# A change to a kernel

A Trainium2 kernel in raw Bass for eight cores. Each change is traced through the code before it is run; then its result is given, and at the end why.

## The inputs

From the reference program:

~~~python
kernel_name = 'mk_sandwich_d1_jaxref_1024_da26eb'
def setup_inputs(seed: int = 0):
    np.random.seed(seed)
    _w = jnp.asarray
    def _L0_attn_setup():
        import jax, jax.numpy as jnp
        import numpy as np
        import math
        EMB = 1024
        HEADS = 16
        W_STD = 0.02
        key = jax.random.key(seed)
        kx, kk, kq, kv, ku = jax.random.split(key, 5)
        b, t, e = (2, 2048, EMB)
        x = jax.random.normal(kx, (b, t, e), dtype=jnp.float32)
        Wk = jax.random.normal(kk, (e, e), dtype=jnp.float32) * W_STD
        Wq = jax.random.normal(kq, (e, e), dtype=jnp.float32) * W_STD
        lim = 1.0 / math.sqrt(e)
        Wv = jax.random.uniform(kv, (e, e), dtype=jnp.float32, minval=-lim, maxval=lim)
        Wu = jax.random.uniform(ku, (e, e), dtype=jnp.float32, minval=-lim, maxval=lim)
        bu = jnp.zeros((e,), dtype=jnp.float32)
        return {'x': x, 'Wk': Wk, 'Wq': Wq, 'Wv': Wv, 'Wu': Wu, 'bu': bu}
    _L0_attn_in = _L0_attn_setup()
    def _L0_ffn_setup():
        import jax, jax.numpy as jnp
        import numpy as np
        R = 64
        key = jax.random.key(seed)
        k1, k2, k3 = jax.random.split(key, 3)
        B, S, D_IN, D_OUT = (8, 4096, 1024, 1024)
        x = jax.random.normal(k1, (B, S, D_IN), dtype=jnp.float32)
        weight = jax.random.normal(k2, (D_OUT, D_IN), dtype=jnp.float32) * (1.0 / np.sqrt(D_IN))
        disha = jax.random.normal(k3, (R, D_OUT), dtype=jnp.float32) * 0.01
        return {'x': x, 'weight': weight, 'disha': disha}
    _L0_ffn_in = _L0_ffn_setup()
    _d = {
        "L0_attn_x": _L0_attn_in["x"],
        "L0_attn_Wk": _L0_attn_in["Wk"],
        "L0_attn_Wq": _L0_attn_in["Wq"],
        "L0_attn_Wv": _L0_attn_in["Wv"],
        "L0_attn_Wu": _L0_attn_in["Wu"],
        "L0_attn_bu": _L0_attn_in["bu"],
        "L0_ffn_weight": _L0_ffn_in["weight"],
        "L0_ffn_disha": _L0_ffn_in["disha"],
    }
    _x0 = _d["L0_attn_x"]
    _d["L0_attn_x"] = jax.random.normal(jax.random.fold_in(jax.random.key(seed), 1), (16, 2048, 1024), dtype=_x0.dtype)
    del _x0
    return _d
~~~

## The kernel

This version passes the check below. Parts that the changes do not touch are left out, as marked.

~~~python
import contextlib
import numpy as np
import ml_dtypes
import concourse.bass as bass
import concourse.mybir as mybir
from concourse.bass_utils import run_bass_kernel_spmd
F32 = mybir.dt.float32
BF16 = mybir.dt.bfloat16
AF = mybir.ActivationFunctionType
ALU = mybir.AluOpType
NB = 2
T = 2048
D = 1024
NTC = 16
NDC = 8
NFC = 8
NW = 4
NUN = NB * NW * NFC
NST = 16
NG = NUN * NST
NGL = NG - NFC * NST
NIT = NB * NTC
QR = 10
EPS = 1e-5
SCALE = 0.125
class Chain:
    def __init__(self, eng, sem):
        self.eng, self.sem, self.n = eng, sem, 0
    def tick(self, inst):
        inst.then_inc(self.sem, 1)
        self.n += 1
    def wait(self):
        self.eng.wait_ge(self.sem, self.n)
class Timetable:
    def __init__(self):
        self.order = []
        self.at = {}
        self.fill = [[] for _ in range(NG)]
        self.head = [[] for _ in range(4)]
        self.tail = []
        self.done = {}
        self.ends = [-9, -9]
        self.due = []
        for n in range(NG // 8 - 1):
            if n % 2 or 8 * n >= NGL:
                self.due.append((8 * n + 10, [("A", n)]))
        for tc in range(NTC):
            self.due.append((self.ln_step(tc) + 12, [("L", tc, 0), ("L", tc, 1)]))
        self.due.sort()
        for c in range(4):
            self.head[c] = [("K", 0, 0, c)]
            if c < 2:
                self.head[c] += [("Q", 0, c, 0)]
            self.head[c] += [("V", 0, 0, 2 * c), ("V", 0, 0, 2 * c + 1)]
            for g in self.head[c]:
                self.enter(g)
        for b in range(NB):
            for w in range(NW):
                self.window(b, w)
        n0 = NIT - 2
        self.tail = [("A", NG // 8 - 1), ("Y", n0, 0), ("Y", n0, 1), ("Y", n0 + 1, 0),
                     ("Y", n0 + 1, 1)]
        for g in self.tail:
            self.enter(g)
        self.services()
    def enter(self, g):
        self.at[g] = len(self.order)
        self.order.append(g)
    @staticmethod
    def step(s):
        if s < NGL:
            u, st = divmod(s, NST)
            return u, st // 8, st % 8
        sub, k = divmod(s - NGL, NST * NFC // 2)
        return NUN - NFC + k // 8, sub, k % 8
    @staticmethod
    def parts(g):
        if g[0] == "gap":
            return g[1]
        if g[0] == "K":
            return NDC - g[2]
        if g[0] == "Q":
            return g[3] + 1
        if g[0] == "A":
            return 2 if 8 * g[1] >= NGL else 4
        if g[0] in ("X", "L"):
            return 4
        return 16 if g[0] == "V" else 8
    @staticmethod
    def weight(g):
        return {"V": 0.5, "X": 0.28, "L": 0.28, "A": 0.28}.get(g[0], 1.0)
    def lay(self, groups, s0, s1):
        def attempt(rate):
            t, ends, due, out = float(s0), list(self.ends), list(self.due), []
            todo = list(groups)
            while todo or (due and due[0][0] < s1):
                if due and due[0][0] <= t:
                    now = due.pop(0)[1]
                elif todo:
                    now = [todo.pop(0)]
                else:
                    t = max(t, due[0][0])
                    continue
                for g in now:
                    if g[0] == "gap":
                        t += g[1]
                        continue
                    t = max(t, ends[-2] + 2)
                    n = self.parts(g)
                    took = max(n * self.weight(g) / rate, 1.0)
                    run = {}
                    for i in range(n):
                        run.setdefault(int(t + i * took / n), []).append(i)
                    out.append((g, run))
                    t += took
                    ends = [ends[-1], max(run)]
            return t, ends, due, out
        lo, hi = 0.5, 40.0
        for _ in range(30):
            mid = (lo + hi) / 2
            if attempt(mid)[0] > s1:
                lo = mid
            else:
                hi = mid
        _, self.ends, self.due, out = attempt(hi)
        for g, run in out:
            self.enter(g)
            for s, i in run.items():
                self.fill[s].append((g, i[0], i[-1] + 1))
            self.done[g] = max(run)
    @staticmethod
    def ln_step(tc):
        return NFC * NST * (1 + tc // 7) + 4 + 18 * (tc % 7)
    def window(self, b, w):
        wi = b * NW + w
        s0 = wi * NFC * NST
        y = [[("Y", (wi - 1) * 4 + t, h) for h in range(2)] for t in range(4)]
        x = [[("X", (wi - 1) * 4 + t, h) for h in range(2)] for t in range(4)]
        f = [[("F", (wi - 1) * 4 + t, h) for h in range(2)] for t in range(4)]
        if w == 0:
            late = [y[0], y[1] + x[0], f[0], y[2] + x[1], f[1], y[3] + x[2], f[2] + x[3],
                    [("gap", 2)] + f[3]]
            for fc in range(NFC):
                g = [("Q", b, 1, 0)] if b and fc == 0 else []
                if fc < 7:
                    g += [("K", b, fc + 1, q) for q in range(4)]
                    g += [("Q", b, 0, fc + 1), ("Q", b, 1, fc + 1)]
                p = fc // 2 + 1
                if p < 4:
                    g += [("V", b, p, 4 * (fc % 2) + i) for i in range(4)]
                if wi:
                    g += late[fc]
                lead = 5 if wi == 0 and fc == 0 else 0
                self.lay(g, s0 + fc * NST + lead, s0 + (fc + 1) * NST - 1)
        elif w < 3:
            q = [("Q", b, w + 1, fc) for fc in range(NFC)]
            self.due += [(s0 + 16 * fc - 15, [q[fc]]) for fc in range(2, NFC)]
            self.due.sort()
            self.lay([q[0], q[1]], s0, s0 + 14)
            gap = ("gap", 2)
            self.lay([*y[0], *y[1], gap, *x[0], gap, *f[0], *y[2], *x[1], gap, *f[1], *y[3], *x[2],
                      gap, *f[2], *x[3], gap, *f[3]], s0 + 15, s0 + 127)
        elif b + 1 < NB:
            gap = ("gap", 2)
            self.lay([], s0, s0 + 14)
            self.lay([*y[0], *y[1], *x[0], gap, *f[0], *y[2], *x[1], gap, *f[1], *y[3], *x[2], gap,
                      *f[2]], s0 + 15, s0 + 94)
            self.lay([*x[3]] + [("K", b + 1, 0, i) for i in range(4)] + [*f[3], ("Q", b + 1, 0, 0)]
                     + [("V", b + 1, 0, i) for i in range(8)], s0 + 94, s0 + 126)
        else:
            gap = ("gap", 2)
            n = NIT - 4
            self.lay([], s0, s0 + 14)
            yl, xl, fl = [[[(k, n + i, h) for h in range(2)] for i in range(2)] for k in "YXF"]
            self.lay([*y[0], *y[1], gap, *x[0], gap, *f[0], *y[2], *x[1], gap, *f[1], *y[3]],
                     s0 + 15, s0 + 73)
            self.lay([*x[2], gap, *f[2], *yl[0], *x[3], gap, *f[3], *yl[1], *xl[0], gap,
                      *fl[0], ("gap", 4), *xl[1], gap, *fl[1]], s0 + 74, s0 + 126)
    def services(self):
        self.dve = [[] for _ in range(NG + len(self.tail) + 1)]
        self.sp = [[] for _ in range(NG + len(self.tail) + 1)]
        self.pool = [[] for _ in range(NG + len(self.tail) + 1)]
        self.wq_order = [(b, w, fc) for b in range(NB) for w in (0, 2, 3) for fc in range(NFC)]
        chain = []
        cost = {"ev": 0.75, "norm": 0.65, "mk": 0.25, "mq": 0.25, "weff": 0.75, "La": 0.7, "Lb": 1.2, "Lc": 0.9,
                "Ya": 0.7, "Yb": 1.2, "Yc": 1.5, "Yd": 0.7, "Ye": 1.2, "Yf": 0.9, "Fa": 0.7, "Fb": 1.2,
                "Fc": 1.2, "Fd": 1.4}
        def put(s, it):
            self.sp[s].append(it)
        def drain(s, upto=None, most=1):
            while chain and (most > 0 or upto in chain):
                it = chain.pop(0)
                most -= cost[it[0]]
                self.dve[s].append(it)
                if it[0] in ("Lb", "Yb", "Ye", "Fb"):
                    self.pool[s].append(("rs", it[0], it[1]))
                if it[0] == "Fd":
                    put(min(s + 1, max(s, NG)), ("out", it[1]))
                    if it[1] + 2 < NIT:
                        put(min(s + 5, max(s, NG)), ("xo", it[1] + 2))
                elif it[0] == "Lc":
                    if it[1] + 1 < NTC:
                        put(s + 1, ("xl", it[1] + 1))
        def after(g, s):
            if g[0] == "V":
                self.dve[s].append(("ev", g))
                if g[3] == 7 and (g[2] + 2 < 4 or g[1] + 1 < NB):
                    nb, np_ = (g[1], g[2] + 2) if g[2] + 2 < 4 else (g[1] + 1, g[2] - 2)
                    self.pool[s].append(("wv", nb, np_))
            elif g[0] == "K":
                self.dve[s].append(("ev", g))
                if g[3] == 3:
                    nb, nf = (g[1], g[2] + 2) if g[2] + 2 < 8 else (g[1] + 1, g[2] - 6)
                    if nb < NB:
                        self.pool[s].append(("wk", nb, nf))
                        mask.append((s + 6, ("mk", nb, nf)))
            elif g[0] == "Q":
                self.dve[s].append(("ev", g))
                if g[2]:
                    i = self.wq_order.index((g[1], 0 if g[2] == 1 else g[2], g[3])) + 2
                    if i < len(self.wq_order):
                        self.pool[s].append(("wq", i))
                        mask.append((s + 6, ("mq", i)))
            elif g[0] == "Y":
                drain(s, ("Yc", g[1] - 1), 0)
                self.dve[s].append(("ev", g))
                chain.extend([("Ya", g[1])] if g[2] == 0 else
                             [(i, g[1]) for i in ("Yb", "Yc", "Yd", "Ye", "Yf")])
                if g[2] == 1:
                    if (g[1] + 2) // 4 == g[1] // 4 and g[1] + 2 < NIT - 2:
                        put(s + 1 if s < NG else s, ("ao", g[1] + 2))
            elif g[0] == "A":
                self.dve[s].append(("ev", g))
                u, sub, _ = self.step(8 * g[1])
                if not (8 * g[1] >= NGL and sub):
                    put(s + 1 if s < NG else s, ("ob", g[1]))
                if u % NFC == NFC - 1 and not (8 * g[1] >= NGL and sub):
                    n = u // NFC * 4 + (2 * sub if 8 * g[1] >= NGL else 0)
                    put(s + 3 if s < NG else s, ("ao", n))
                    put(s + 3 if s < NG else s, ("ao", n + 1))
            elif g[0] == "X":
                self.dve[s].append(("ev", g))
            elif g[0] == "L":
                self.dve[s].append(("ev", g))
                if g[2] == 1:
                    put(s + 1, ("ls", g[1]))
            else:
                drain(s, ("Fd", g[1] - 1), 0)
                self.dve[s].append(("ev", g))
                chain.extend([("Fa", g[1])] if g[2] == 0 else
                             [("Fb", g[1]), ("Fc", g[1]), ("Fd", g[1])])
        mask = [(0, ("mk", 0, 1)), (0, ("mq", 1)), (7, ("mk", 0, 2)), (7, ("mq", 2))]
        room = 0.0
        self.pool[0] = [("wk", 0, 2), ("wq", 2), ("wv", 0, 2)]
        for s in range(NG):
# ... lines 256 to 259 left out
                self.dve[s].append(("norm", s // 8))
            if 8 <= s < 72 and s % 4 == 0:
                self.pool[s].append(("wu" if s < 40 else "wf", (s - 8) // 4 % 8))
            if wi == 0 and fc == 7 and st < 8:
                chain.append(("weff", st))
            if wi == 1 and k == 0:
                self.sp[s].append(("xo", 0))
                self.sp[s].append(("xo", 1))
            if wi == 0 and k == 120:
                self.sp[s].append(("xl", 0))
            if 1 <= wi <= 3 and s in [self.ln_step(tc) for tc in range(NTC)]:
                tc = [self.ln_step(tc) for tc in range(NTC)].index(s)
                chain[:0] = [("La", tc), ("Lb", tc), ("Lc", tc)]
            if wi == 3 and k % 5 == 0 and k // 5 < NTC:
                put(s + 8, ("lt", k // 5))
            while mask and mask[0][0] <= s:
                self.dve[s].append(mask.pop(0)[1])
            for g, _, hi in self.fill[s]:
                if hi == self.parts(g):
                    after(g, s)
            room = min(room, 0.5) + (1.5 if k < 112 and wi % NW == 0 else 1.1 if s >= NGL else 1.0)
            had = len(self.dve[s])
            room -= sum(cost[it[0]] for it in self.dve[s])
            drain(s, None, room)
# ... lines 284 to 293 left out
        for items in self.pool:
# ... lines 295 to 297 left out
def build_nc():
    tt = Timetable()
    nc = bass.Bass("TRN2", target_bir_lowering=False)
    x_d = nc.dram_tensor("x", [NB, T, D], F32, kind="ExternalInput").ap()
    w_d = {k: nc.dram_tensor(k, [D, D], F32, kind="ExternalInput").ap()
           for k in ("wk", "wq", "wu", "wf")}
    w_d["wv"] = nc.dram_tensor("wv", [512, 2048], F32, kind="ExternalInput").ap()
    bu_d = nc.dram_tensor("bu", [1, D], F32, kind="ExternalInput").ap()
    disha_d = nc.dram_tensor("disha", [64, D], F32, kind="ExternalInput").ap()
    mku_d = nc.dram_tensor("mku", [128, 128], BF16, kind="ExternalInput").ap()
    mkl_d = nc.dram_tensor("mkl", [128, 128], BF16, kind="ExternalInput").ap()
    ln_d = nc.dram_tensor("ln_b", [T, D], BF16).ap()
    o_d = nc.dram_tensor("o_b", [2, D, 512], BF16).ap()
    out_d = nc.dram_tensor("out", [NB, T, D], F32, kind="ExternalOutput").ap()
    es = contextlib.ExitStack()
    def sb(name, shape, dt):
        return es.enter_context(nc.sbuf_tensor(name, shape, dt))
    def pst(name, n):
        return es.enter_context(nc.psum_tensor(name, [128, n], F32))
    def sem(name):
        return es.enter_context(nc.semaphore(name))
# ... lines 319 to 328 left out
    ob = [sb(f"ob{j}", [128, 512], BF16) for j in range(2)]
# ... lines 330 to 344 left out
    def fam(pfx):
        t = sb(pfx, [128, 2 * 18], F32)
        return [dict(st=t[:, 18 * j:18 * j + 12], mv=t[:, 18 * j + 12:18 * j + 14],
                     mean=t[:, 18 * j + 12:18 * j + 13], var=t[:, 18 * j + 13:18 * j + 14],
                     rstd=t[:, 18 * j + 14:18 * j + 15], nb=t[:, 18 * j + 15:18 * j + 16],
                     ve=t[:, 18 * j + 16:18 * j + 17], nm=t[:, 18 * j + 17:18 * j + 18])
                for j in range(2)]
# ... lines 352 to 362 left out
    m_wk, m_wq, d2_rdy, weff = sem("m_wk"), sem("m_wq"), sem("d2_rdy"), sem("weff")
    ld_x = [sem(f"ld_x{j}") for j in range(4)]
    ln1_st, ln1a, ln1b = sem("ln1_st"), sem("ln1a"), sem("ln1b")
    idn_v, tr_mm, tr_ev = sem("idn_v"), sem("tr_mm"), sem("tr_ev")
    st_ln = sem("st_ln")
    ln_ld1 = sem("ln_ld1")
    ones_v = sem("ones_v")
    s_mm, p_exp, av_mm, nrm = sem("s_mm"), sem("p_exp"), sem("av_mm"), sem("nrm")
    f_mm, f_ev = sem("f_mm"), sem("f_ev")
    st_ob = [sem(f"st_ob{j}") for j in range(2)]
# ... lines 373 to 380 left out
    def sync_program(e):
        def lnx_dst(tc):
            return lnxt[:].rearrange("p (dc t) -> p dc t", dc=NDC)[:, :, tc * 128:(tc + 1) * 128]
# ... lines 384 to 395 left out
        for s in range(NG + len(tt.tail) + 1):
            for it in tt.sp[s]:
                if it[0] == "ao":
                    n = it[1]
                    wi, t = divmod(n, 4)
                    if n == 0:
                        e.wait_ge(weff, 8)
                    if n >= 2:
                        e.wait_ge(f_mm, tt.at[("Y", n - 2, 1)] + 1)
                    done = 64 * (wi + 1) if wi < NB * NW - 1 else 64 * (wi + 1 + t // 2)
                    e.wait_ge(st_ob[0], done)
                    e.wait_ge(st_ob[1], done)
                    e.dma_start(aot[n % 2][:].rearrange("p (ec q) -> p ec q", ec=NDC),
                                o_d[wi % 2].rearrange("(ec p) q -> p ec q", p=128)
                                [:, :, t * 128:(t + 1) * 128]).then_inc(ld_ao[n % 2], 16)
                elif it[0] == "ob":
                    n = it[1]
                    k = a_order.index(n)
                    u, sub, _ = tt.step(8 * n)
                    wi, fc = divmod(u, NFC)
                    q0, nq = (2 * sub, 2) if 8 * n >= NGL else (0, 4)
                    e.wait_ge(f_ev, tt.at[("A", n)] + 1)
                    if fc == 0 and wi >= 2:
                        e.wait_ge(f_mm, tt.at[("Y", (wi - 2) * 4 + 3, 1)] + 1)
                    e.dma_start(o_d[wi % 2, fc * 128:(fc + 1) * 128, q0 * 128:(q0 + nq) * 128],
                                obt[k % 2][:, 0:nq * 128]).then_inc(st_ob[k % 2], 16)
                elif it[0] == "out":
                    n = it[1]
# ... lines 424 to 426 left out
                elif it[0] == "ls":
                    tc = it[1]
                    e.wait_ge(f_ev, tt.at[("L", tc, 1)] + 1)
                    e.dma_start(ln_d[tc * 128:(tc + 1) * 128, :], lnt[:]).then_inc(st_ln, 16)
                elif it[0] == "xo":
                    n = it[1]
                    if n < 2:
                        e.wait_ge(ln1a, NTC)
                    else:
                        e.wait_ge(st_out[n % 2], 16 * (n // 2))
                    e.dma_start(xt[n % 2][:], x_d[n // NTC, (n % NTC) * 128:(n % NTC + 1) * 128, :]
                                ).then_inc(ld_x[n % 2], 16)
                elif it[0] == "xl":
                    tc = it[1]
                    if tc == 0:
                        e.wait_ge(ln1a, NTC)
                    else:
                        e.wait_ge(ln1b, tc)
                    e.dma_start(xt[2][:], x_d[1, tc * 128:(tc + 1) * 128, :]).then_inc(ld_x[2], 16)
                else:
                    tc = it[1]
                    e.wait_ge(st_ln, 16 * (tc + 1))
                    if tc == 0:
                        e.wait_ge(f_mm, tt.at[("Q", 0, 3, 7)] + 1)
                    e.dma_start(lnx_dst(tc), ln_d[tc * 128:(tc + 1) * 128, :]
                                .rearrange("p (dc t) -> p dc t", dc=NDC)).then_inc(ln_ld1, 16)
        for j in range(2):
            e.wait_ge(st_out[j], 16 * NIT // 2)
    def pe_program(e):
        def s_step(s):
            u, sub, j = tt.step(s)
            b, w, fc = u // 32, (u // 8) % 4, u % 8
            ps = psS[s % 2]
            if u == 0 and sub == 0:
                e.wait_ge(f_ev, max(tt.at[("Q", 0, 0, 0)], tt.at[("K", 0, 0, (2 * j + 1) // 4)]) + 1)
            elif sub == 0 and j == 0:
                e.wait_ge(f_ev, max(tt.at[("Q", b, w, fc)], tt.at[("K", b, fc, 3)]) + 1)
            if s >= 2:
                e.wait_ge(p_exp, s - 1)
            q0 = (u % QR) * 512 + sub * 256
            for i in range(2):
                k0 = fc * T + (2 * j + i) * 128
                e.matmul(ps[:, i * 256:(i + 1) * 256], kfm[0:64, k0:k0 + 128],
                         qf[0:64, q0:q0 + 256], start=(i == 0), stop=True,
                         tile_position=(0, 0), skip_group_check=True)
                m = e.matmul(ps[:, 512 + i * 256:512 + (i + 1) * 256], kfm[64:128, k0:k0 + 128],
                             qf[64:128, q0:q0 + 256], start=(i == 0), stop=True,
                             tile_position=(64, 0), skip_group_check=True)
            m.then_inc(s_mm, 1)
        def av_step(s):
            u, sub, j = tt.step(s)
            b, w, fc = u // 32, (u // 8) % 4, u % 8
            n = s // 8
            ps, p = psO[n % 2], pt[s % 4]
            if s == 0:
                e.wait_ge(ones_v, 1)
            if j == 0 and n >= 2:
                e.wait_ge(nrm, n - 1)
            if u == 0 and sub == 0:
                e.wait_ge(f_ev, tt.at[("V", 0, 0, j)] + 1)
            elif sub == 0 and j == 0 and w == 0 and fc % 2 == 0:
                e.wait_ge(f_ev, tt.at[("V", b, fc // 2, 7)] + 1)
            e.wait_ge(p_exp, s + 1)
            for i in range(2):
                kc = 2 * j + i
                for h in range(2):
                    for qb in range(2):
                        v0 = (kc * 16 + fc * 2 + h) * 65
                        c0 = (h * 2 + qb) * 66
                        m = e.matmul(ps[:, c0:c0 + 65],
                                     p[:, h * 512 + i * 256 + qb * 128:
                                       h * 512 + i * 256 + (qb + 1) * 128],
                                     vp[:, v0:v0 + 65],
                                     start=(kc == 0 and h == 0 and qb == 0), stop=(kc == NTC - 1),
                                     skip_group_check=True)
            m.then_inc(av_mm, 1)
        def ln_wait(b, c):
            if b == 0:
                e.wait_ge(tr_ev, 8 * (c + 1))
            else:
                e.wait_ge(ln_ld1, 64 * (c + 1))
        def group(g, lo, hi):
            gi = tt.at[g]
            ps = psF[gi % 2]
            if lo == 0 and gi >= 2:
                e.wait_ge(f_ev, gi - 1)
            if g[0] == "K":
                _, b, fc, q = g
                if lo == 0:
                    e.wait_ge(m_wk, b * NFC + fc + 1)
                    if fc == 0:
                        ln_wait(b, q)
# ... lines 519 to 587 left out
            if hi == tt.parts(g):
                m.then_inc(f_mm, 1)
        def turn(tc):
            for h in range(2):
# ... lines 592 to 603 left out
        first = [g for c in range(4) for g in tt.head[c]]
        for tc in range(6):
            turn(tc)
        for i, g in enumerate(first):
# ... lines 608 to 610 left out
            if i in (4, 8):
                s_step(i // 2 - 2)
                s_step(i // 2 - 1)
        e.wait_ge(tr_ev, 2 * NTC)
        def paired(s):
            return s // (NFC * NST) % NW == 0
        for s in range(NG):
            if paired(s):
                if s % 2 == 0:
# ... lines 620 to 652 left out
        def normalise(tc):
            e.wait_ge(ln1_st, tc + 1)
            if tc >= 4:
                e.wait_ge(tr_mm, 2 * (tc - 3))
            f = fam1[tc % 2]
            e.activation(lnp[tc % 4][:], xt[tc % 4][:], AF.Identity, bias=f["nb"],
                         scale=f["rstd"]).then_inc(ln1a, 1)
        def turned(tc):
            for h in range(2):
                e.wait_ge(tr_mm, 2 * tc + h + 1)
                dst = lnxt[:].rearrange("p (dc t) -> p dc t", dc=NDC)
                e.activation(dst[:, 4 * h:4 * h + 4, tc * 128:(tc + 1) * 128],
                             psO[h][:, :].rearrange("p (dc t) -> p dc t", dc=4), AF.Copy
                             ).then_inc(tr_ev, 1)
        def exp(s):
            e.wait_ge(s_mm, s + 1)
            if s >= 4:
                e.wait_ge(av_mm, s - 3)
            e.activation(pt[s % 4][:, :], psS[s % 2][:, :], AF.Exp, scale=SCALE
                         ).then_inc(p_exp, 1)
# ... lines 673 to 687 left out
    def dve_program(e):
        own = Chain(e, dve_own)
        def stats(f, src):
            e.bn_stats(f["st"][:, 0:6], src[:, 0:512])
            own.tick(e.bn_stats(f["st"][:, 6:12], src[:, 512:1024]))
        def moments(f):
            own.wait()
            own.tick(e.bn_aggr(f["mv"], f["st"]))
            own.wait()
            e.tensor_scalar(f["ve"], f["var"], EPS, None, ALU.add).then_inc(v_rdy, 1)
        def evict(g):
            gi = tt.at[g]
            ps = psF[gi % 2]
            e.wait_ge(f_mm, gi + 1)
            if g[0] == "K":
                _, b, fc, q = g
                if b:
                    e.wait_ge(s_mm, ((b * NW - 1) * NFC + fc + 1) * NST)
                op = e.tensor_copy(kfm[:, fc * T + q * 512:fc * T + (q + 1) * 512], ps[:, :])
            elif g[0] == "Q":
                _, b, w, fc = g
                u = (b * NW + w) * NFC + fc
                if u >= QR:
                    e.wait_ge(s_mm, (u - QR + 1) * NST)
                op = e.tensor_copy(qf[:, (u % QR) * 512:(u % QR + 1) * 512], ps[:, :])
            elif g[0] == "V":
                _, b, p, tp = g
                if b:
                    e.wait_ge(av_mm, ((b * NW - 1) * NFC + 2 * p + 2) * NST)
                op = e.tensor_copy(
                    vp[:].rearrange("p (tc g c) -> p tc g c", tc=NTC, g=16)
                    [:, 2 * tp:2 * tp + 2, 4 * p:4 * p + 4, 0:64],
                    ps[:, :].rearrange("p (tc g c) -> p tc g c", tc=2, g=4))
            elif g[0] == "A":
# ... lines 722 to 729 left out
                else:
                    if k >= 2:
                        e.wait_ge(st_ob[k % 2], 16 * (k // 2))
                    op = e.tensor_copy(obt[k % 2][:, 0:w], ps[:, 0:w])
            elif g[0] == "X":
# ... lines 735 to 779 left out
        def mask_wk(b, fc):
            n = b * NFC + fc
            e.wait_ge(ld_wk[n % 2], 16 * (n // 2 + 1))
            e.tensor_mul(wkb[n % 2][:, 0:128], wkb[n % 2][:, 0:128], mkl[:]).then_inc(m_wk, 1)
        def mask_wq(i):
            fc = tt.wq_order[i][2]
            e.wait_ge(ld_wq[i % 2], 16 * (i // 2 + 1))
            c = wqb[i % 2][:, fc * 128:(fc + 1) * 128]
            e.tensor_mul(c, c, mku[:]).then_inc(m_wq, 1)
        def ln1_head(tc):
            f = fam1[tc % 2]
            e.wait_ge(ld_x[tc % 4], 16 * (tc // 4 + 1))
            if tc >= 2:
                e.wait_ge(ln1a, tc - 1)
            stats(f, xt[tc % 4])
            moments(f)
            e.tensor_scalar(f["nm"], f["mean"], -1.0, None, ALU.mult).then_inc(v_rdy, 1)
# ... lines 797 to 807 left out
        first = [g for c in range(4) for g in tt.head[c]]
# ... lines 809 to 933 left out
        def load_wk(b, fc):
            n = b * NFC + fc
            if n >= 2:
                pb, pf = divmod(n - 2, NFC)
                e.wait_ge(f_mm, tt.at[("K", pb, pf, 3)] + 1)
            e.dma_start(wkb[n % 2][:, 0:(NDC - fc) * 128],
                        w_d["wk"][fc * 128:(fc + 1) * 128, fc * 128:D]).then_inc(ld_wk[n % 2], 16)
        def load_wq(i):
            fc = tt.wq_order[i][2]
            if i >= 2:
                pb, pw, pf = tt.wq_order[i - 2]
                e.wait_ge(f_mm, tt.at[("Q", pb, 1 if pw == 0 else pw, pf)] + 1)
            e.dma_start(wqb[i % 2][:, 0:(fc + 1) * 128],
                        w_d["wq"][fc * 128:(fc + 1) * 128, 0:(fc + 1) * 128]
                        ).then_inc(ld_wq[i % 2], 16)
        def load_wv(b, p):
            n = b * 4 + p
            if n >= 2:
                e.wait_ge(f_mm, tt.at[("V", (n - 2) // 4, (n - 2) % 4, 7)] + 1)
            e.dma_start(wvb[n % 2][:], w_d["wv"][p * 128:(p + 1) * 128, :]
                        ).then_inc(ld_wv[n % 2], 16)
# ... lines 955 to 996 left out
_NC_CACHE = None
def kernel(L0_attn_x, L0_attn_Wk, L0_attn_Wq, L0_attn_Wv, L0_attn_Wu,
# ... lines 999 to 1013 left out
    if _NC_CACHE is None:
        _NC_CACHE = build_nc()
# ... lines 1016 to 1026 left out
~~~

## The check

Each version is built for the chip and then run in the instruction-level simulator with its race detector on. The run must end, and the outputs must be finite and agree with the reference within bounds. A version can fail by a data race, a semaphore race, a deadlock, NaN or inf, wrong values, a read of memory that it has not written, or a refusal by the build. The simulator fills memory that was never written with NaN and refuses most reads of bytes that still belong to an earlier tile.

## Change 1, to the kernel above

~~~diff
--- before.py
+++ after.py
@@ -21,6 +21,8 @@
 NGL = NG - NFC * NST
 NIT = NB * NTC
 QR = 10
+TB = 9
+PACE0, PACE1, PACE2 = 25, 34, 22
 EPS = 1e-5
 SCALE = 0.125
 class Chain:
@@ -37,16 +39,14 @@
         self.at = {}
         self.fill = [[] for _ in range(NG)]
         self.head = [[] for _ in range(4)]
-        self.tail = []
         self.done = {}
-        self.ends = [-9, -9]
-        self.due = []
-        for n in range(NG // 8 - 1):
-            if n % 2 or 8 * n >= NGL:
-                self.due.append((8 * n + 10, [("A", n)]))
-        for tc in range(NTC):
-            self.due.append((self.ln_step(tc) + 12, [("L", tc, 0), ("L", tc, 1)]))
-        self.due.sort()
+        self.units = [(0, w, fc) for fc in range(NFC) for w in range(2)]
+        first = [(w, fc) for k in range(4) for w, fc in ((0, 2 * k), (0, 2 * k + 1), (1, k))]
+        self.units += [(1, w, fc) for w, fc in first + [(1, fc) for fc in range(4, NFC)]]
+        for b in range(NB):
+            at = 16 + 32 * b
+            self.units[at:at] = [(b, w, fc) for w in (2, 3) for fc in range(NFC)]
+        self.pos = {g: u for u, g in enumerate(self.units)}
         for c in range(4):
             self.head[c] = [("K", 0, 0, c)]
             if c < 2:
@@ -54,9 +54,7 @@
             self.head[c] += [("V", 0, 0, 2 * c), ("V", 0, 0, 2 * c + 1)]
             for g in self.head[c]:
                 self.enter(g)
-        for b in range(NB):
-            for w in range(NW):
-                self.window(b, w)
+        self.schedule()
         n0 = NIT - 2
         self.tail = [("A", NG // 8 - 1), ("Y", n0, 0), ("Y", n0, 1), ("Y", n0 + 1, 0),
                      ("Y", n0 + 1, 1)]
@@ -87,101 +85,135 @@
             return 4
         return 16 if g[0] == "V" else 8
     @staticmethod
-    def weight(g):
-        return {"V": 0.5, "X": 0.28, "L": 0.28, "A": 0.28}.get(g[0], 1.0)
-    def lay(self, groups, s0, s1):
-        def attempt(rate):
-            t, ends, due, out = float(s0), list(self.ends), list(self.due), []
-            todo = list(groups)
-            while todo or (due and due[0][0] < s1):
-                if due and due[0][0] <= t:
-                    now = due.pop(0)[1]
-                elif todo:
-                    now = [todo.pop(0)]
-                else:
-                    t = max(t, due[0][0])
-                    continue
-                for g in now:
-                    if g[0] == "gap":
-                        t += g[1]
-                        continue
-                    t = max(t, ends[-2] + 2)
-                    n = self.parts(g)
-                    took = max(n * self.weight(g) / rate, 1.0)
-                    run = {}
-                    for i in range(n):
-                        run.setdefault(int(t + i * took / n), []).append(i)
-                    out.append((g, run))
-                    t += took
-                    ends = [ends[-1], max(run)]
-            return t, ends, due, out
-        lo, hi = 0.5, 40.0
-        for _ in range(30):
-            mid = (lo + hi) / 2
-            if attempt(mid)[0] > s1:
-                lo = mid
-            else:
-                hi = mid
-        _, self.ends, self.due, out = attempt(hi)
-        for g, run in out:
-            self.enter(g)
-            for s, i in run.items():
-                self.fill[s].append((g, i[0], i[-1] + 1))
-            self.done[g] = max(run)
+    def cost(g):
+        return {"V": 0.12, "X": 0.06, "L": 0.06, "A": 0.06}.get(g[0], 0.216)
     @staticmethod
     def ln_step(tc):
-        return NFC * NST * (1 + tc // 7) + 4 + 18 * (tc % 7)
-    def window(self, b, w):
-        wi = b * NW + w
-        s0 = wi * NFC * NST
-        y = [[("Y", (wi - 1) * 4 + t, h) for h in range(2)] for t in range(4)]
-        x = [[("X", (wi - 1) * 4 + t, h) for h in range(2)] for t in range(4)]
-        f = [[("F", (wi - 1) * 4 + t, h) for h in range(2)] for t in range(4)]
-        if w == 0:
-            late = [y[0], y[1] + x[0], f[0], y[2] + x[1], f[1], y[3] + x[2], f[2] + x[3],
-                    [("gap", 2)] + f[3]]
+        return 24 + 14 * tc
+    @staticmethod
+    def turn_step(tc):
+        return NUN // 2 * NST - 124 + 4 * tc
+    def lists(self):
+        q = [(0, w, fc) for fc in range(1, NFC) for w in range(2)]
+        q += [(0, w, fc) for w in (2, 3) for fc in range(NFC)]
+        q += [(1, w, fc) for fc in range(NFC) for w in range(2)]
+        q += [(1, w, fc) for w in (2, 3) for fc in range(NFC)]
+        want = {"Q": [], "K": [], "V": [], "Y": [], "A": [], "X": [], "F": [], "L": []}
+        for b, w, fc in q:
+            u = self.pos[(b, w, fc)]
+            late = NST * u - 12
+            if b == 0 and w == 3:
+                late = min(late, NST * (self.pos[(0, 3, 0)] - 1) + 2 * fc)
+            want["Q"].append((late, ("Q", b, w, fc)))
+        for i in range(len(want["Q"]) - 2, -1, -1):
+            late, g = want["Q"][i]
+            want["Q"][i] = (min(late, want["Q"][i + 1][0] - 6), g)
+        for b in range(NB):
             for fc in range(NFC):
-                g = [("Q", b, 1, 0)] if b and fc == 0 else []
-                if fc < 7:
-                    g += [("K", b, fc + 1, q) for q in range(4)]
-                    g += [("Q", b, 0, fc + 1), ("Q", b, 1, fc + 1)]
-                p = fc // 2 + 1
-                if p < 4:
-                    g += [("V", b, p, 4 * (fc % 2) + i) for i in range(4)]
-                if wi:
-                    g += late[fc]
-                lead = 5 if wi == 0 and fc == 0 else 0
-                self.lay(g, s0 + fc * NST + lead, s0 + (fc + 1) * NST - 1)
-        elif w < 3:
-            q = [("Q", b, w + 1, fc) for fc in range(NFC)]
-            self.due += [(s0 + 16 * fc - 15, [q[fc]]) for fc in range(2, NFC)]
-            self.due.sort()
-            self.lay([q[0], q[1]], s0, s0 + 14)
-            gap = ("gap", 2)
-            self.lay([*y[0], *y[1], gap, *x[0], gap, *f[0], *y[2], *x[1], gap, *f[1], *y[3], *x[2],
-                      gap, *f[2], *x[3], gap, *f[3]], s0 + 15, s0 + 127)
-        elif b + 1 < NB:
-            gap = ("gap", 2)
-            self.lay([], s0, s0 + 14)
-            self.lay([*y[0], *y[1], *x[0], gap, *f[0], *y[2], *x[1], gap, *f[1], *y[3], *x[2], gap,
-                      *f[2]], s0 + 15, s0 + 94)
-            self.lay([*x[3]] + [("K", b + 1, 0, i) for i in range(4)] + [*f[3], ("Q", b + 1, 0, 0)]
-                     + [("V", b + 1, 0, i) for i in range(8)], s0 + 94, s0 + 126)
-        else:
-            gap = ("gap", 2)
-            n = NIT - 4
-            self.lay([], s0, s0 + 14)
-            yl, xl, fl = [[[(k, n + i, h) for h in range(2)] for i in range(2)] for k in "YXF"]
-            self.lay([*y[0], *y[1], gap, *x[0], gap, *f[0], *y[2], *x[1], gap, *f[1], *y[3]],
-                     s0 + 15, s0 + 73)
-            self.lay([*x[2], gap, *f[2], *yl[0], *x[3], gap, *f[3], *yl[1], *xl[0], gap,
-                      *fl[0], ("gap", 4), *xl[1], gap, *fl[1]], s0 + 74, s0 + 126)
+                if b or fc:
+                    want["K"] += [(NST * self.pos[(b, 0, fc)] - 12, ("K", b, fc, i))
+                                  for i in range(4)]
+            for p in range(4):
+                if b or p:
+                    want["V"] += [(NST * self.pos[(b, 0, 2 * p)] - 22 + i, ("V", b, p, i))
+                                  for i in range(8)]
+        for n in range(NIT - 2):
+            late = (NUN // 4 * NST + 24 + PACE0 * n if n < TB else
+                    NUN // 2 * NST + 10 + PACE1 * (n - TB) if n < NTC else
+                    NUN // 2 * NST + 202 + PACE2 * (n - NTC))
+            for k in "YXF":
+                want[k] += [(late, (k, n, h)) for h in range(2)]
+        for n in range(NG // 8 - 1):
+            if n % 2 or 8 * n >= NGL:
+                want["A"].append((8 * n, ("A", n)))
+        for tc in range(NTC):
+            want["L"] += [(self.ln_step(tc) + 20, ("L", tc, h)) for h in range(2)]
+        return want
+    def ready(self, g):
+        end = self.done.get
+        k = g[0]
+        if k == "K":
+            _, b, fc, i = g
+            t = end(("K", b, fc - 2, 3), -9) + 8 if fc > 1 else end(("K", b - 1, fc + 6, 3), -9) + 8
+            if b:
+                t = max(t, NST * (self.pos[(0, 3, fc)] + 1) + 1, self.turn_step(4 * i + 3) + 8)
+            return t
+        if k == "V":
+            _, b, p, i = g
+            t = end(("V", b, p - 2, 7), -9) + 10 if p > 1 else end(("V", b - 1, p + 2, 7), -9) + 10
+            if b:
+                t = max(t, NST * (self.pos[(0, 3, 2 * p + 1)] + 1) + 3,
+                        self.turn_step(2 * i + 1) + 8)
+            return t
+        if k == "Q":
+            _, b, w, fc = g
+            t = NST * (self.pos[(b, w, fc)] - QR + 1) + 2
+            i = self.wq_order.index((b, 0 if w == 1 else w, fc))
+            if i > 1:
+                pb, pw, pf = self.wq_order[i - 2]
+                t = max(t, end(("Q", pb, 1 if pw == 0 else pw, pf), -9) + 8)
+            if b and w < 2 and fc == 0:
+                t = max(t, self.turn_step(4 * w + 3) + 8)
+            return t
+        if k == "A":
+            return 8 * g[1] + 10
+        if k == "L":
+            return self.ln_step(g[1]) + 10
+        _, n, h = g
+        if h:
+            return end((k, n, 0))
+        if k == "Y":
+            b, w = n // NTC, n // 4 % 4
+            if n >= NIT - 4:
+                t = NGL + NFC * NST // 2 + 16
+            else:
+                t = NST * (self.pos[(b, w, NFC - 1)] + 1) + 14
+            if n:
+                t = max(t, end(("Y", n - 1, 1), 9999) + 6)
+            if n > 1:
+                t = max(t, end(("F", n - 2, 1), 9999) + 9, end(("Y", n - 2, 1)) + 7)
+            return t
+        if k == "X":
+            return end(("Y", n, 1), 9999) + 11
+        return max(end(("X", n, 1), 9999) + 3, end(("F", n - 1, 1), 9999 if n else -9) + 6)
+    @staticmethod
+    def budget(s):
+        return (0.6 if s < 64 else 0.5 if s < NUN // 4 * NST else 0.56 if s < NUN // 2 * NST else
+                0.72 if s < NUN // 2 * NST + 192 else 0.48 if s < NGL else 0.7)
+    def schedule(self):
+        self.wq_order = [(b, w, fc) for b in range(NB) for w in (0, 2, 3) for fc in range(NFC)]
+        want = self.lists()
+        now, left, spare, bank = None, 0.0, 0.0, [-9, -9]
+        part = 0
+        for s in range(3, NG):
+            left = min(left, 0.0) + self.budget(s)
+            if s % 2:
+                left += min(spare, 0.3)
+            while left > 0:
+                if now is None:
+                    some = [v[0] for v in want.values() if v and self.ready(v[0][1]) <= s]
+                    if not some or 2 * (bank[-2] // 2 + 1) > s:
+                        break
+                    now, part = min(some)[1], 0
+                    want[now[0]].pop(0)
+                    self.enter(now)
+                    self.fill[s].append((now, 0, 0))
+                elif not self.fill[s] or self.fill[s][-1][0] != now:
+                    self.fill[s].append((now, part, part))
+                part += 1
+                left -= self.cost(now)
+                self.fill[s][-1] = (now, self.fill[s][-1][1], part)
+                if part == self.parts(now):
+                    bank = [bank[-1], s]
+                    self.done[now] = s
+                    now = None
+            spare = max(left, 0.0)
+        assert now is None and not any(want.values()), (now, want)
     def services(self):
         self.dve = [[] for _ in range(NG + len(self.tail) + 1)]
         self.sp = [[] for _ in range(NG + len(self.tail) + 1)]
         self.pool = [[] for _ in range(NG + len(self.tail) + 1)]
-        self.wq_order = [(b, w, fc) for b in range(NB) for w in (0, 2, 3) for fc in range(NFC)]
-        chain = []
+        chain, stored = [], set()
         cost = {"ev": 0.75, "norm": 0.65, "mk": 0.25, "mq": 0.25, "weff": 0.75, "La": 0.7, "Lb": 1.2, "Lc": 0.9,
                 "Ya": 0.7, "Yb": 1.2, "Yc": 1.5, "Yd": 0.7, "Ye": 1.2, "Yf": 0.9, "Fa": 0.7, "Fb": 1.2,
                 "Fc": 1.2, "Fd": 1.4}
@@ -227,17 +259,21 @@
                 chain.extend([("Ya", g[1])] if g[2] == 0 else
                              [(i, g[1]) for i in ("Yb", "Yc", "Yd", "Ye", "Yf")])
                 if g[2] == 1:
-                    if (g[1] + 2) // 4 == g[1] // 4 and g[1] + 2 < NIT - 2:
+                    stored.add(("Y", g[1]))
+                    if ("ob", g[1] + 2) in stored:
                         put(s + 1 if s < NG else s, ("ao", g[1] + 2))
             elif g[0] == "A":
                 self.dve[s].append(("ev", g))
                 u, sub, _ = self.step(8 * g[1])
                 if not (8 * g[1] >= NGL and sub):
                     put(s + 1 if s < NG else s, ("ob", g[1]))
-                if u % NFC == NFC - 1 and not (8 * g[1] >= NGL and sub):
-                    n = u // NFC * 4 + (2 * sub if 8 * g[1] >= NGL else 0)
-                    put(s + 3 if s < NG else s, ("ao", n))
-                    put(s + 3 if s < NG else s, ("ao", n + 1))
+                b, w, fc = self.units[u]
+                if fc == NFC - 1 and not (8 * g[1] >= NGL and sub):
+                    n = (b * NW + w) * 4
+                    for i in range(2 if 8 * g[1] >= NGL else 4):
+                        stored.add(("ob", n + i))
+                        if n + i < 2 or ("Y", n + i - 2) in stored:
+                            put(s + 3 if s < NG else s, ("ao", n + i))
             elif g[0] == "X":
                 self.dve[s].append(("ev", g))
             elif g[0] == "L":
@@ -260,24 +296,24 @@
                 self.dve[s].append(("norm", s // 8))
             if 8 <= s < 72 and s % 4 == 0:
                 self.pool[s].append(("wu" if s < 40 else "wf", (s - 8) // 4 % 8))
-            if wi == 0 and fc == 7 and st < 8:
-                chain.append(("weff", st))
-            if wi == 1 and k == 0:
+            if 112 <= s < 120:
+                chain.append(("weff", s - 112))
+            if s == NUN // 4 * NST - 24:
                 self.sp[s].append(("xo", 0))
                 self.sp[s].append(("xo", 1))
-            if wi == 0 and k == 120:
+            if s == 6:
                 self.sp[s].append(("xl", 0))
-            if 1 <= wi <= 3 and s in [self.ln_step(tc) for tc in range(NTC)]:
+            if s in [self.ln_step(tc) for tc in range(NTC)]:
                 tc = [self.ln_step(tc) for tc in range(NTC)].index(s)
                 chain[:0] = [("La", tc), ("Lb", tc), ("Lc", tc)]
-            if wi == 3 and k % 5 == 0 and k // 5 < NTC:
-                put(s + 8, ("lt", k // 5))
+            if s in [self.turn_step(tc) for tc in range(NTC)]:
+                put(s, ("lt", [self.turn_step(tc) for tc in range(NTC)].index(s)))
             while mask and mask[0][0] <= s:
                 self.dve[s].append(mask.pop(0)[1])
             for g, _, hi in self.fill[s]:
                 if hi == self.parts(g):
                     after(g, s)
-            room = min(room, 0.5) + (1.5 if k < 112 and wi % NW == 0 else 1.1 if s >= NGL else 1.0)
+            room = min(room, 0.5) + 1.05
             had = len(self.dve[s])
             room -= sum(cost[it[0]] for it in self.dve[s])
             drain(s, None, room)
@@ -307,7 +343,7 @@
     mku_d = nc.dram_tensor("mku", [128, 128], BF16, kind="ExternalInput").ap()
     mkl_d = nc.dram_tensor("mkl", [128, 128], BF16, kind="ExternalInput").ap()
     ln_d = nc.dram_tensor("ln_b", [T, D], BF16).ap()
-    o_d = nc.dram_tensor("o_b", [2, D, 512], BF16).ap()
+    o_d = nc.dram_tensor("o_b", [NB * NW, D, 512], BF16).ap()
     out_d = nc.dram_tensor("out", [NB, T, D], F32, kind="ExternalOutput").ap()
     es = contextlib.ExitStack()
     def sb(name, shape, dt):
@@ -402,22 +438,23 @@
                         e.wait_ge(weff, 8)
                     if n >= 2:
                         e.wait_ge(f_mm, tt.at[("Y", n - 2, 1)] + 1)
-                    done = 64 * (wi + 1) if wi < NB * NW - 1 else 64 * (wi + 1 + t // 2)
-                    e.wait_ge(st_ob[0], done)
-                    e.wait_ge(st_ob[1], done)
+                    k = tt.pos[(wi // NW, wi % NW, NFC - 1)]
+                    if n >= NIT - 4:
+                        k = NUN - 1
+                    e.wait_ge(st_ob[0], 16 * (k // 2 + 1))
+                    e.wait_ge(st_ob[1], 16 * ((k + 1) // 2))
                     e.dma_start(aot[n % 2][:].rearrange("p (ec q) -> p ec q", ec=NDC),
-                                o_d[wi % 2].rearrange("(ec p) q -> p ec q", p=128)
+                                o_d[wi].rearrange("(ec p) q -> p ec q", p=128)
                                 [:, :, t * 128:(t + 1) * 128]).then_inc(ld_ao[n % 2], 16)
                 elif it[0] == "ob":
                     n = it[1]
                     k = a_order.index(n)
                     u, sub, _ = tt.step(8 * n)
-                    wi, fc = divmod(u, NFC)
+                    b, w, fc = tt.units[u]
+                    wi = b * NW + w
                     q0, nq = (2 * sub, 2) if 8 * n >= NGL else (0, 4)
                     e.wait_ge(f_ev, tt.at[("A", n)] + 1)
-                    if fc == 0 and wi >= 2:
-                        e.wait_ge(f_mm, tt.at[("Y", (wi - 2) * 4 + 3, 1)] + 1)
-                    e.dma_start(o_d[wi % 2, fc * 128:(fc + 1) * 128, q0 * 128:(q0 + nq) * 128],
+                    e.dma_start(o_d[wi, fc * 128:(fc + 1) * 128, q0 * 128:(q0 + nq) * 128],
                                 obt[k % 2][:, 0:nq * 128]).then_inc(st_ob[k % 2], 16)
                 elif it[0] == "out":
                     n = it[1]
@@ -455,7 +492,7 @@
     def pe_program(e):
         def s_step(s):
             u, sub, j = tt.step(s)
-            b, w, fc = u // 32, (u // 8) % 4, u % 8
+            b, w, fc = tt.units[u]
             ps = psS[s % 2]
             if u == 0 and sub == 0:
                 e.wait_ge(f_ev, max(tt.at[("Q", 0, 0, 0)], tt.at[("K", 0, 0, (2 * j + 1) // 4)]) + 1)
@@ -475,7 +512,7 @@
             m.then_inc(s_mm, 1)
         def av_step(s):
             u, sub, j = tt.step(s)
-            b, w, fc = u // 32, (u // 8) % 4, u % 8
+            b, w, fc = tt.units[u]
             n = s // 8
             ps, p = psO[n % 2], pt[s % 4]
             if s == 0:
@@ -613,7 +650,7 @@
                 s_step(i // 2 - 1)
         e.wait_ge(tr_ev, 2 * NTC)
         def paired(s):
-            return s // (NFC * NST) % NW == 0
+            return True
         for s in range(NG):
             if paired(s):
                 if s % 2 == 0:
@@ -706,7 +743,7 @@
                 op = e.tensor_copy(kfm[:, fc * T + q * 512:fc * T + (q + 1) * 512], ps[:, :])
             elif g[0] == "Q":
                 _, b, w, fc = g
-                u = (b * NW + w) * NFC + fc
+                u = tt.pos[(b, w, fc)]
                 if u >= QR:
                     e.wait_ge(s_mm, (u - QR + 1) * NST)
                 op = e.tensor_copy(qf[:, (u % QR) * 512:(u % QR + 1) * 512], ps[:, :])
~~~

### Trace

**Step 1, hunks in order.**
- Constants TB, PACE0..2 are added.
- `__init__`: `due` and `ends` go. `units` and `pos` arrive, `schedule()` replaces `window`, and `tail` is assigned later.
- `weight`, `lay` and `window` become `cost`, `lists`, `ready`, `budget` and `schedule`. `ln_step` is retimed and `turn_step` is new.
- `services`: `ao` is gated by a `stored` set, and xo, xl, L and lt are retimed.
- `o_d` grows to `[NB * NW, D, 512]`.
- `sync_program`: the `st_ob` waits of `ao` use `tt.pos`, and `ob` loses its wait on `f_mm`.
- `s_step` and `av_step` decode `tt.units[u]`, `paired` is always True, and the Q eviction uses `tt.pos`.

**Step 2, is `units` a permutation with the right tail?** The first list gives 16 pairs for b=0: (0,0,0), (0,1,0), (0,0,1)... For b=1, `first` has 12 entries and four more follow, 16 in all. Inserting 16 at index 16 gives 48, and inserting 16 at index 48 appends. The total is 64 = NUN. Hence pos(0,2,fc)=16+fc, pos(0,3,fc)=24+fc, pos(1,0,0)=32, and pos(1,3,fc)=56+fc. `step` sends s ≥ NGL=896 to units 56..63, so the split last window still holds (1,3,fc).

**Step 3, do the unchanged eviction waits still name the last reader?** K waits for `s_mm` ≥ `((b * NW - 1) * NFC + fc + 1) * NST` = (24+fc+1)*16. The last b=0 reader of kfm chunk fc is (0,3,fc), unit 24+fc, so the number still fits. V waits for `av_mm` ≥ (24+2p+2)*16, and the last reader of pair p is (0,3,2p+1), unit 25+2p. That fits too.

**Step 4, the Q ring.** Writer and reader both use slot pos % 10. Q(1,1,1) has pos 37, slot 7, and waits for `s_mm` ≥ 28*16, the end of unit 27, the slot's previous owner. The last, pos 63, waits for 54*16=864, before the reordered steps begin at 896. No slot is overwritten early.

**Step 5, readers' waits in the new order.** `s_step` waits on Q(b,w,fc) and K(b,fc,3) at the start of each unit after unit 0. Unit 1, (0,1,0), needs Q(0,1,0), which the head enters through `c < 2`. `av_step` waits for V only at w==0 and even fc. In b=0, (0,0,fc) precedes (0,1,fc). In b=1 the order is (0,0),(0,1),(1,0),(0,2),(0,3),(1,1), so w=0 again comes first. Every first read of vp is covered.

**Step 6, `ao` against `ob`.** Store k goes to obt[k%2] and st_ob[k%2]. For n=0, pos(0,0,7)=14: st_ob[0] ≥ 128 (stores 0,2..14, eight) and st_ob[1] ≥ 112 (1..13, seven). For window (0,1), k=15: both 128. For n=28, k=63: both 512, and 64 stores exist (k=0..55 plus the eight of sub 0). The eviction waits `st_ob[k % 2], 16 * (k // 2)` before reusing obt, so each parity has one store in flight and the counts are exact. The removed `f_mm` wait guarded reuse of `o_d[wi % 2]`. With eight planes no plane is written twice.

**Step 7, is each `ao` issued once and in order?** At A of fc 7, `stored` gets four tiles (two in the last window), and `ao` goes out for tiles below 2 or with Y(n-2) stored. Otherwise Y(n-2)'s hook emits it. The two conditions close each other. Tiles 30 and 31 never enter as "ob". Their data come from the sub-1 branch of `evict`, which is left out and unchanged.

**Step 8, can the schedule order itself into a deadlock?** Nothing asserts the deadlines, so load is estimated.
- Up to step 64: K(0,1) and K(0,2) 11.2, V(0,1) 15.4, some Q, about 29 against 61*0.6=36.6.
- Up to 256: K 24, V 46, Q about 23, L 8, A 4: 105 against about 132.
- 419..512: V(1,0) 15.4, K(1,0) 6.9, two output tiles 15, A 1.4: 39 against 52. About 13 is left to start K(1,1) and V(1,1).
- 512..672: K 24, V 46, Q 15, four to five tiles 33, A 2.4: 120 less that early work, against 115. Deadlines carry 12 to 22 steps of slack.

In total about 470 is needed against 596, so the closing assert should hold. The 512..672 stretch is the tight one.

**Step 9, Q list order for b=1.** The list alternates (1,0,fc) and (1,1,fc), though pos(1,1,4)=44 is far ahead of pos(1,0,5)=39. Q(1,1,4) is ready at 35*16+2=562, while unit 39 starts at 624. Q(1,1,6) is ready at 594 and Q(1,0,7) is needed at 672. No head of the list blocks an urgent one.

**Step 10, lnxt reload.** `lt` 0 is at step 388 and waits for `f_mm` of Q(0,3,7), whose target is 382 and readiness at least 354. K(0,7) and V(0,3) finish before their units at 224 and 192. So every b=0 reader precedes the overwrite in `f_mm` order. K(1,0,i) is held to `turn_step(4i+3)+8`: 408, 424, 440, 456.

**Step 11, shared `ln_ld1`.** Sixteen loads increment one semaphore, and `ln_wait` tests 64*(c+1). The Trainium skill's DMA page warns that several DMAs in flight on one semaphore can satisfy a count before an earlier one has fully landed. K(1,0,0) can now test 64 while loads 4 and 5 are in flight. Before, its fill came at least 11 steps after the last load's slot. The printed lines show no wait made for an order between that wait and load 4 in either version, so the formal structure is unchanged but the overlap is more real. This stays open as a possible semaphore race, not a certain one.

**Step 12, L moved to step 24.** `xl` 0 at step 6 waits `ln1a` ≥ 16, so xt[2] is free. La, Lb and Lc cost 2.8 against at least ten steps of 1.05 before the L group, with norms and a few evictions between. Lc should precede L's eviction on VectorE, though no drain forces it. L now overlaps the wu and wf loads and weff. Whether those share lnt's bytes is in left-out lines.

**Step 13, `paired` True to the end.** The loop body at lines 620 to 652 is left out, so the look-ahead's guard at NG cannot be read. `schedule` respects pairs through `2*(bank[-2]//2+1) > s`. Groups complete one at a time, so `f_mm` and `f_ev` order equals `tt.order`.

**Step 14, weighing.** The index remappings agree everywhere they can be read, and the deleted DRAM wait is replaced by separate planes. The open risks are `ln_ld1` sharing (C), a missed deadline (D) and the unseen paired tail. The riskiest new access is the b=1 K read of lnxt among ongoing reloads, held by `e.wait_ge(ln_ld1, 64 * (c + 1))`. A pass is forecast, with moderate confidence.

Verdict before the run: it passes the check (chance of passing: 66 in 100).

### Result

The version failed with a semaphore race.

~~~text
SemaphoreRace: PE (I-8001) waits for semaphore $126 ln_ld1 >= 64, which can be met by SP (I-26470) (incremented it to 32), SP (I-26472) (incremented it to 48), SP (I-26474) (incremented it to 64) and also by SP (I-26470) (incremented it to 32), SP (I-26472) (incremented it to 48), SP (I-26474) (incremented it to 64), SP (I-26488) (incremented it to 112): on hardware the wait may pass after either.
~~~

## Trying a fix

Step 11 found this fault: PE's `ln_ld1 >= 64` is `ln_wait(1, 0)`, and SP's increment to 112 is load 6, unordered against the wait. Each load must follow its predecessor's landing. Waiting at the producer also covers readers in left-out lines.

~~~diff
--- before.py
+++ after.py
@@ -486,4 +486,6 @@
                     if tc == 0:
                         e.wait_ge(f_mm, tt.at[("Q", 0, 3, 7)] + 1)
+                    else:
+                        e.wait_ge(ln_ld1, 16 * tc)
                     e.dma_start(lnx_dst(tc), ln_d[tc * 128:(tc + 1) * 128, :]
                                 .rearrange("p (dc t) -> p dc t", dc=NDC)).then_inc(ln_ld1, 16)
~~~

SP now issues load tc only after `ln_ld1` has reached 16*tc, so every increment beyond a count is ordered after the increments which that count needs. All awaited loads are already issued, so no cycle arises. The `st_ob` waits are safe already, since the eviction of store k waits for its predecessor of the same parity. The remaining risk is a second fault in the retimed services or the left-out paired loop, hidden until now. Chance of passing: 77 in 100.

The patched version deadlocked.

~~~text
DeadlockException: Deadlock detected!
simulate(): machine quiescent with 5 timeline(s) still parked — deadlock:
  Core 0: PE waits for DVE, DVE waits for PE.
  Core 0: PE is stuck at I-13466 (EventSemaphore, just before kernel.py:602): ln2_b (Sem141) is 15 and must be >= 16. DVE I-24640 (TensorScalarPtr, kernel.py:929) would add 1, but comes 7 instructions after I-24633, where DVE is stuck; 16 more instructions would add to it.
  Core 0: DVE is stuck at I-24633 (EventSemaphore, just before kernel.py:779): f_mm (Sem132) is 348 and must be >= 349. PE I-13470 (Matmult, kernel.py:602) would add 1, but comes 4 instructions after I-13466, where PE is stuck; 131 more instructions would add to it.
[cut]
~~~

### A second try, on top of the first

The first fault no longer shows; another that it hid does. PE's wait for `ln2_b` at 16 sits 4 instructions before the matmul that brings `f_mm` to 349, which fits X(15,0), a group of four parts; its operand likely comes from Yf(15). VectorE waits for that 349, an `evict` of group 348, 7 instructions before its sixteenth `ln2_b` increment. `ready` starts X(n) 11 steps after Y(n,1), but only the budget `room` drains Yd to Yf before it, and the X branch of `after` forces nothing. Change 1's constant 1.05 and new dates set it off. A repair must put Yf ahead of X's first part and of norms that need later attention steps, so it drains at the start of the pair of steps. L has the same gap, without a forced Lc, mended alike. The message is cut after core 0.

~~~diff
--- before.py
+++ after.py
@@ -290,4 +290,7 @@
         self.pool[0] = [("wk", 0, 2), ("wq", 2), ("wv", 0, 2)]
         for s in range(NG):
+            for g, _, _ in self.fill[s] + self.fill[s + 1 - s % 2]:
+                if g[0] in ("X", "L"):
+                    drain(s, ("Yf" if g[0] == "X" else "Lc", g[1]), 0)
             u, st = divmod(s, NST)
             wi, fc = divmod(u, NFC)
~~~

Every X or L group now finds its Yf or Lc ahead of its eviction on VectorE and ahead of that pair's norms, so the printed cycle cannot form. Where the budget had already drained them the loop does nothing. Forced items can still wait for an `xo` load that SP reaches late, if Fd of two tiles before is drained with them, and other thinly spaced services or the tail may hide a further fault. Chance of passing: 66 in 100.

The patched version passed the check.

The run confirms the patched version in the simulator; it was not run on a chip. Neither the second hunk nor its L half was run alone. The first try's "Each load must follow its predecessor's landing" is too strong: for the counts that `ln_wait` tests, 64 apart, order is needed only before loads 4, 8 and 12. The other `e.wait_ge(ln_ld1, 16 * tc)` waits are surplus for those counts, and give up overlapping reloads; the readers' calls in left-out lines cannot be checked. That `ln2_b` comes from Yf guesses at left-out lines. No run separates the constant 1.05 from the new dates, so its share in the deadlock is not shown.

## Why change 1 failed

A wait for at least 64 is safe if every uncounted increment is ordered after the wait or after the four loads it counts. The Trainium skill's DMA page gives the danger: later loads' early engine increments can fill the count while load 3 is incomplete, so a chip could multiply stale `lnxt` columns (not run). Before the change the schedule kept readers and reloads apart: the last reload sat at step 83 of its window and the readers were laid from step 94. The printed lines show no wait made for this order, and which order the check followed in the passing version cannot be read from them.

The second fault has its own rule. Where one engine's queue holds both the work that makes a group's operand and that group's eviction, the making must come first, because PE cannot finish the group without it. It must also precede any item that waits for work PE issues after the group. The budget `room` drains the chain by estimated cost and `ready` dates X by steps; neither knows of the other. The old dates left the chain steps enough to come first in VectorE's queue, though nothing printed forced it there.

The trace in hindsight. Step 11 found the place and quoted the right warning, but left it "a possible semaphore race, not a certain one", and step 14 forecast a pass over it. The weak link is "so the formal structure is unchanged": it leans on the passing code, whose readers came after the last load's slot, a protection that step 11 itself counted as eleven steps and that the change removed. It weighed loads 4 and 5, while `return NUN // 2 * NST - 124 + 4 * tc` puts load 6 near the earliest reader too.

The second fault was within reach of step 12, which noted of L that "no drain forces it". The same question put to X, whose branch of `after` only appends an eviction, leads to the deadlock. Step 8 estimated PE's load against deadlines, but no step weighed VectorE's chain in the b=1 stretch. The missed deadline of step 8 was only a risk, and no run reports one. The recounts of steps 3, 4 and 6 hold.

To carry over. When a retiming lets a reader start while later DMAs on the same semaphore are still in flight, check whether the waited count can be reached only by the loads it stands for. Ask the same of every operand made by a queue that is filled by a cost budget: is it forced ahead of its reader's eviction? A distance in schedule steps is no edge by itself, and an order that came with the old dates must be checked again under the new ones.
